# A change to a kernel

A Trainium2 kernel in raw Bass. Each change is traced through the code before it is run; then its result is given, and at the end why.

## The inputs

The reference program's inputs, by name, type and shape:

~~~text
x: float32 [2, 1024, 256]
ctx_1024: float32 [2, 64, 256]
mask_Bx1x1xS2_ff0: float32 [2, 1, 1, 64]
L0_attn_fwd_norm: float32 [256]
L0_attn_fwd_inproj: float32 [1024, 256]
L0_attn_fwd_convw: float32 [512, 4]
L0_attn_fwd_convb: float32 [512]
L0_attn_fwd_xproj: float32 [96, 512]
L0_attn_fwd_dtw: float32 [512, 64]
L0_attn_fwd_dtb: float32 [512]
L0_attn_fwd_Alog: float32 [512, 16]
L0_attn_fwd_Dp: float32 [512]
L0_attn_fwd_outproj: float32 [256, 512]
L0_attn_bwd_norm: float32 [256]
L0_attn_bwd_inproj: float32 [1024, 256]
L0_attn_bwd_convw: float32 [512, 4]
L0_attn_bwd_convb: float32 [512]
L0_attn_bwd_xproj: float32 [96, 512]
L0_attn_bwd_dtw: float32 [512, 64]
L0_attn_bwd_dtb: float32 [512]
L0_attn_bwd_Alog: float32 [512, 16]
L0_attn_bwd_Dp: float32 [512]
L0_attn_bwd_outproj: float32 [256, 512]
L0_attn_normf: float32 [256]
L0_xattn_Wq: float32 [256, 256]
L0_xattn_Wk: float32 [256, 256]
L0_xattn_Wv: float32 [256, 256]
L0_xattn_Wo: float32 [256, 256]
L0_ffn_ln1_g: float32 [256]
L0_ffn_ln1_b: float32 [256]
L0_ffn_ln2_g: float32 [256]
L0_ffn_ln2_b: float32 [256]
L0_ffn_w_qkv: float32 [256, 768]
L0_ffn_w_o: float32 [256, 256]
L0_ffn_w_gate: float32 [256, 8]
L0_ffn_w1: float32 [8, 256, 1024]
L0_ffn_b1: float32 [8, 1024]
L0_ffn_w2: float32 [8, 1024, 256]
L0_ffn_b2: float32 [8, 256]
L1_attn_norm_w: float32 [256]
L1_attn_in_proj_w: float32 [1024, 256]
L1_attn_conv_w: float32 [512, 1, 4]
L1_attn_conv_b: float32 [512]
L1_attn_x_proj_w: float32 [48, 512]
L1_attn_dt_proj_w: float32 [512, 16]
L1_attn_dt_proj_b: float32 [512]
L1_attn_A_log: float32 [512, 16]
L1_attn_D: float32 [512]
L1_attn_out_proj_w: float32 [256, 512]
L1_xattn_Wq: float32 [256, 256]
L1_xattn_bq: float32 [256]
L1_xattn_Wk: float32 [256, 256]
L1_xattn_bk: float32 [256]
L1_xattn_Wv: float32 [256, 256]
L1_xattn_bv: float32 [256]
L1_xattn_Wo: float32 [256, 256]
L1_xattn_bo: float32 [256]
L1_ffn_cn_w1: float32 [256, 256]
L1_ffn_cn_b1: float32 [256]
L1_ffn_cn_w2: float32 [256, 128]
L1_ffn_cn_b2: float32 [128]
L1_ffn_cn_w3: float32 [128, 64]
L1_ffn_cn_b3: float32 [64]
L1_ffn_cn_w4: float32 [64, 1]
L1_ffn_cn_b4: float32 [1]
L1_ffn_gc_w1: float32 [256, 128]
L1_ffn_gc_b1: float32 [128]
L1_ffn_gc_w2: float32 [128, 64]
L1_ffn_gc_b2: float32 [64]
L1_ffn_gc_w3: float32 [64, 1]
L1_ffn_gc_b3: float32 [1]
L1_ffn_adaptive_range: float32 [1]
~~~

## The kernel

This version passes the check below. Parts that the changes do not touch are left out, as marked.

~~~python
from contextlib import ExitStack
import concourse.bass as bass
from concourse import mybir
F32 = mybir.dt.float32
BF16 = mybir.dt.bfloat16
ACT = mybir.ActivationFunctionType
ALU = mybir.AluOpType
AX = mybir.AxisListType
P = 128
B, S, D = 2, 1024, 256
T = B * S
KD = D // P
CH = 512
NCH = T // CH
# ... lines 15 to 24 left out
        self.nc, self.ctx, self.dram = nc, ctx, dram
# ... lines 26 to 31 left out
        self.core, self.stack = core, ExitStack()
# ... lines 33 to 40 left out
        core = self.core
# ... lines 42 to 45 left out
        for sem in self.sems:
            core.nc.gpsimd.sem_clear(sem)
        core.cleared += self.sems
    def sb(self, name, shape, dt=F32):
        return self.stack.enter_context(self.core.nc.sbuf_tensor(self.tag + name, shape, dt))
    def psum(self, name, shape, dt=F32):
        return self.stack.enter_context(self.core.nc.psum_tensor(self.tag + name, shape, dt))
    def sem(self, name):
        self.sems.append(self.core.nc.alloc_semaphore(self.tag + name))
        return self.sems[-1]
# ... lines 56 to 60 left out
def tok(c, n=1):
    return bass.ds(c * CH, n * CH)
def start(core, consts):
    nc = core.nc
    with core.scope() as s:
# ... lines 66 to 74 left out
        def _(dve):
            dve.memset(ones[:], 1.0 / D)
# ... lines 77 to 87 left out
def norm(core, consts, src, dst, center, weight=None, bias=None, add_to=None, prefetch=()):
    with core.scope() as s:
        psum = s.psum("stat", [P, 2 * NCH, CH])
        square = s.sb("square", [P, KD, T])
# ... lines 92 to 131 left out
        def _(dve):
            if center:
                for c in range(NCH):
                    dve.wait_ge(mean_ready, c + 1)
                    cs = slice(c * CH, (c + 1) * CH)
                    dve.tensor_tensor(dst[:, :, cs], src[:, :, cs],
                                      psum[:, c, :].unsqueeze(1).to_broadcast([P, KD, CH]),
                                      ALU.subtract).then_inc(centered, 1)
            for c in range(NCH):
                cs = slice(c * CH, (c + 1) * CH)
                dve.wait_ge(rstd_ready, c + 1)
                if weight is None:
                    dve.tensor_tensor(dst[:, :, cs], body[:, :, cs],
                                      rstd[:, c, :].unsqueeze(1).to_broadcast([P, KD, CH]),
# ... lines 146 to 151 left out
                if bias is not None:
                    for k in range(KD):
                        dve.wait_ge(scaled, KD * c + k + 1)
                        dve.tensor_scalar(dst[:, k, cs], dst[:, k, cs], bias[:, k:k + 1], None, ALU.add)\
# ... lines 156 to 160 left out
        def _(act):
# ... lines 162 to 166 left out
            for c in range(NCH):
                act.wait_ge(var_ready, c + 1)
                act.activation(rstd[:, c, :], psum[:, c + NCH, :], ACT.Ln, bias=consts["eps"][:, 0:1])\
# ... lines 170 to 180 left out
def mixers(core, consts, xn, res, x, runs, post, source=None):
    dram = core.dram
    CHUNKS = [(r, b, c) for r in range(len(runs)) for b in range(B) for c in range(BCH)]
# ... lines 184 to 186 left out
    with core.scope() as s:
# ... lines 188 to 190 left out
        w_out = s.sb("w_out", [P, EB, D])
# ... lines 192 to 464 left out
        def _(dve):
# ... lines 466 to 478 left out
            def keep(g, i):
# ... lines 480 to 484 left out
                else:
                    dve.tensor_copy(state[:, i - 1:i + 1].unsqueeze(2), psum[:, at - 1:at + 1, CH - 1:CH]).then_inc(kept, 1)
# ... lines 487 to 501 left out
            def center(c):
                dve.wait_ge(ln_mean, c + 1)
                dve.tensor_tensor(res[:, :, at(c)], x[:, :, at(c)], stat(c, 0).unsqueeze(1).to_broadcast([P, KD, CH]),
                                  ALU.subtract).then_inc(ln_centered, 1)
            def scale_xn(c):
                dve.wait_ge(rms_rstd_ready, c + 1)
                dve.tensor_tensor(xn[:, :, at(c)], res[:, :, at(c)],
                                  rms_rstd[c % 2].unsqueeze(1).to_broadcast([P, KD, CH]), ALU.mult).then_inc(xn_ready, 1)
# ... lines 510 to 547 left out
        def _(act):
# ... lines 549 to 553 left out
            def rms_of(c):
# ... lines 555 to 557 left out
                act.activation(rms_rstd[c % 2], stat(c, 1), ACT.Ln, bias=consts["eps"][:, 1:2], scale=1.0 + EPS)\
# ... lines 559 to 561 left out
            def ln_of(c):
                if c >= 2:
                    act.wait_ge(res_ready, KD * (c - 1))
                act.activation(ln_rstd[c % 2], stat(c, 1), ACT.Ln, bias=consts["eps"][:, 0:1]).then_inc(ln_log, 1)
                act.wait_ge(ln_log, c + 1)
                act.activation(ln_rstd[c % 2], ln_rstd[c % 2], ACT.Exp, scale=-0.5).then_inc(ln_rstd_ready, 1)
            def silu_conv(m):
                w = tile["conv", 0, m]
                act.wait_ge(work_ready[w % 2], w // 2 + 1)
                act.activation(u[:, 0, m, :], bank(w), ACT.Silu, bias=cols[0][:, 0, m:m + 1])\
# ... lines 572 to 578 left out
            def store_conv(g, m):
# ... lines 580 to 583 left out
                act.activation(u[:, g % 2, m, :], bank(w), ACT.Identity, bias=cols[CHUNKS[g][0]][:, 0, m:m + 1])\
# ... lines 585 to 605 left out
            def store_steps(g, m):
                w, bias = tile["dt", g, m], cols[CHUNKS[g][0]][:, 1, m:m + 1]
                act.wait_ge(work_ready[w % 2], w // 2 + 1)
                act.activation(dt[:, g % 2, m, :], bank(w), ACT.Abs, bias=bias)
                act.activation(relu[:, m, :], bank(w), ACT.Relu, bias=bias).then_inc(work_free[w % 2], 1)
# ... lines 611 to 614 left out
            def soft_log(g):
                act.wait_ge(soft_step, g + 1)
                act.activation(dt[:, g % 2, :, :], dt[:, g % 2, :, :], ACT.Ln, bias=consts["one"][:, 0:1])\
# ... lines 618 to 627 left out
            def log_var(g):
                w = tile["var", g, 0]
                act.wait_ge(work_ready[w % 2], w // 2 + 1)
                act.activation(rstd[g % 2], bank(w), ACT.Ln, bias=consts["eps"][:, 0:1]).then_inc(work_free[w % 2], 1)
# ... lines 632 to 813 left out
HD = D // H
SK = 64
QT = S // P
HB = P // HD
PAIRS = H // 2
def cross_attention(core, consts, name, x, causal):
    dram = core.dram
    with core.scope() as s:
        w = s.sb("w", [P, 4, KD, D])
        bias = s.sb("bias", [P, 3, KD])
        v_bias = s.sb("v_bias", [1, D])
        ctx = s.sb("ctx", [P, KD, B, 2, SK])
        pick = s.sb("pick", [P, KD, P])
        h = s.sb("h", [P, KD, T])
        q = s.sb("q", [P, KD, T])
# ... lines 829 to 842 left out
        banks = s.psum("banks", [P, 8, CH])
# ... lines 844 to 881 left out
        def _(sp):
# ... lines 883 to 886 left out
            sp.dma_start(bias[:], dram[name + "_bias"]).then_inc(bias_loaded, 16)
# ... lines 888 to 899 left out
        def _(pe):
# ... lines 901 to 907 left out
            def values_of():
                pe.wait_ge(v_loaded, 2 * 16)
                pe.wait_ge(made, 2)
                for b in range(B):
                    for k in range(KD):
                        pe.matmul(banks[:, SC + 1, b * D:(b + 1) * D], ctx[:, k, b, :, :].rearrange("p c s -> p (c s)"),
                                  w[:, 2, k, :], start=(k == 0), stop=False)
                    mm = pe.matmul(banks[:, SC + 1, b * D:(b + 1) * D], ones_row[:], v_bias[:], start=False, stop=True)
# ... lines 916 to 953 left out
            def rows(c, p):
# ... lines 955 to 975 left out
                if late_here:
                    pe.wait_ge(mask_ready, 1)
                    for r in range(HH):
                        mm = pe.matmul(banks[:, SC + r, 0:KD * P], consts["identb"][:],
                                       late[:, 0:SK].unsqueeze(1).to_broadcast([P, 2 * KD, SK]),
                                       start=False, stop=True)
                if not causal:
# ... lines 983 to 985 left out
                    for r in range(HH):
                        mm = pe.matmul(banks[:, SC + r, :], ones3[r * VW:r * VW + 3, :],
                                       maskb[r * VW:r * VW + 3, b, :].unsqueeze(1).to_broadcast([3, 4 * KD, SK]),
# ... lines 989 to 1081 left out
        def _(dve):
            def center(c):
                dve.wait_ge(mean_ready, c + 1)
                dve.tensor_tensor(h[:, :, at(c)], x[:, :, at(c)],
                                  stat_bank(c, 0).unsqueeze(1).to_broadcast([P, KD, CH]), ALU.subtract)\
                   .then_inc(centered, 1)
            def scale(c):
                dve.wait_ge(rstd_ready, c + 1)
                dve.tensor_tensor(h[:, :, at(c)], h[:, :, at(c)],
                                  rstd[:, c % 2, :].unsqueeze(1).to_broadcast([P, KD, CH]), ALU.mult)\
# ... lines 1092 to 1108 left out
            def add(c, m):
                dve.wait_ge(out_ready, KD * c + m + 1)
                xs = x[:, m, at(c)]
                dve.scalar_tensor_tensor(out=xs, in0=banks[:, GB + m, :], scalar=bias[:, 2, m:m + 1], in1=xs,
                                         op0=ALU.add, op1=ALU.add).then_inc(added, 1)
            dve.memset(ones_row[:], 1.0).then_inc(made, 1)
            dve.tensor_copy(ones_pair[:], consts["pair_mask"][:].unsqueeze(2).to_broadcast([P, 2, HD])).then_inc(made, 1)
# ... lines 1116 to 1137 left out
            for b in range(B):
                for hb in range(KD):
                    dve.tensor_tensor(kd[:, b, hb, :, :],
                                      keys[:, hb, b * SK:(b + 1) * SK].unsqueeze(1).to_broadcast([P, HB, SK]),
                                      consts["head_mask"][:].unsqueeze(2).to_broadcast([P, HB, SK]),
                                      ALU.mult).then_inc(kd_ready, 1)
            dve.wait_ge(v_ready, 1)
            for b in range(B):
                for j in range(2):
                    last = dve.tensor_scalar(
                        vd[:, b, :, j, :],
                        banks[:, SC + 1, b * D:(b + 1) * D].rearrange("p (g j e) -> p g j e", j=2, e=HD)[:, :, j, :],
# ... lines 1150 to 1170 left out
        def _(act):
# ... lines 1172 to 1176 left out
            def log_var(c):
# ... lines 1178 to 1180 left out
                act.activation(rstd[:, c % 2, :], stat_bank(c, 1), ACT.Ln, bias=consts["eps"][:, 0:1]).then_inc(log_ready, 1)
# ... lines 1182 to 1184 left out
            def store_q(c):
                for m in range(KD):
                    act.wait_ge(q_ready, KD * c + m + 1)
                    act.activation(q[:, m, at(c)], banks[:, GB + m, :], ACT.Identity, bias=bias[:, 0, m:m + 1])\
# ... lines 1189 to 1194 left out
            def exp_scores(c, k):
                b = c // BCH
                for half in range(2):
# ... lines 1198 to 1204 left out
                    else:
                        act.activation(to, scores, ACT.Exp, scale=HD ** -0.5, bias=key_cols[:, b:b + 1])\
# ... lines 1207 to 1226 left out
            for m in range(KD):
                act.activation(keys[:, m, :], banks[:, SC, m * P:(m + 1) * P], ACT.Identity, bias=bias[:, 1, m:m + 1])\
# ... lines 1229 to 1248 left out
        def _(pool):
# ... lines 1250 to 1259 left out
            def spread_max(c, i):
# ... lines 1261 to 1264 left out
                pool.tensor_copy(spread[:, i, :, 0:H], nmax[:, i % 2, :].unsqueeze(1).to_broadcast([P, HH, H]))\
# ... lines 1266 to 1290 left out
E = 8
F = 1024
FB = F // P
def self_attention(core, consts, x, h, res, lns):
    dram = core.dram
    with core.scope() as s:
        w_qk = s.sb("w_qk", [P, KD, 2 * D])
        w_v = s.sb("w_v", [P, KD, D])
        w_o = s.sb("w_o", [P, KD, D])
# ... lines 1300 to 1316 left out
        banks = s.psum("banks", [P, 8, CH])
# ... lines 1318 to 1338 left out
        qk_d = core.nc.dram_tensor("qk_parts", (2, PARTS, H, HD, T), BF16, kind="Internal").ap()
# ... lines 1340 to 1417 left out
        def _(pe):
# ... lines 1419 to 1450 left out
            def values(p):
# ... lines 1452 to 1460 left out
                for t in range(2 * p, 2 * p + 2):
                    for k in range(KD):
                        mm = pe.matmul(banks[:, V_BANKS[p], t % 2 * D:(t % 2 + 1) * D], h[:, k, t * P:(t + 1) * P],
# ... lines 1464 to 1592 left out
            with pe.Fori(0, NCH // 2) as c2:
                for j in range(2):
                    for m in range(KD):
                        pe.wait_ge(out_free, c2 * 4 + 2 * j + m + 1)
                        for k in range(KD):
                            mm = pe.matmul(banks[:, 2 * j + m, :], w_o[:, k, m * P:(m + 1) * P],
                                           o[:, k, bass.ds(c2 * 2 * CH + j * CH, CH)],
# ... lines 1600 to 1602 left out
        def _(dve):
            dve.sem_inc(out_free, 4)
            def center(c):
                dve.wait_ge(ln_mean, c + 1)
                dve.tensor_tensor(res[:, :, tok(c)], x[:, :, tok(c)],
                                  banks[:, MEANS[c], :].unsqueeze(1).to_broadcast([P, KD, CH]),
# ... lines 1609 to 1654 left out
            def norm_heads(q, half):
# ... lines 1656 to 1661 left out
                dve.tensor_tensor(on[:, t0:t0 + QT // 2, g * HH:(g + 1) * HH, :], m[:, :, :, 0:HD],
                                  rden[:, half].to_broadcast([P, QT // 2, HH, HD]), ALU.mult).then_inc(misc_read, 1)
# ... lines 1664 to 1707 left out
            with dve.Fori(0, NCH // 2) as c2:
                for j in range(2):
                    for m in range(KD):
                        dve.wait_ge(res_ready, KD * NCH)
                        dve.wait_ge(out_ready, c2 * 4 + 2 * j + m + 1)
                        r = res[:, m, bass.ds(c2 * 2 * CH + j * CH, CH)]
                        dve.tensor_tensor(r, banks[:, 2 * j + m, :], r, ALU.add).then_inc(out_free, 1)
        @block.scalar
        def _(act):
# ... lines 1717 to 1721 left out
            def rstd_of(c):
# ... lines 1723 to 1725 left out
                act.activation(rstd[:, c % 2, 0, :], banks[:, VARS[c], :], ACT.Ln, bias=consts["eps"][:, 1:2],
# ... lines 1727 to 1731 left out
                act.activation(rstd[:, c % 2, 1, :], banks[:, VARS[c], :], ACT.Ln, bias=consts["eps"][:, 0:1])\
# ... lines 1733 to 1802 left out
        def _(pool):
# ... lines 1804 to 1806 left out
                pool.tensor_tensor(parts[:, c % 2, 2, m, :], rest[:, m % 2, :], parts[:, c % 2, 1, m, :], ALU.subtract)\
                    .then_inc(split3, 1)
            def scale_res(c):
                pool.wait_ge(h_ready, KD * (c + 1))
                pool.wait_ge(res_rstd, c + 1)
                for k in range(KD):
                    pool.tensor_tensor(res[:, k, tok(c)], res[:, k, tok(c)], rstd[:, c % 2, 1, :], ALU.mult)\
                        .then_inc(res_ready, 1)
            pool.memset(v[:, :, :, HD + 1:VW], 0.0).then_inc(pads_made, 1)
            pool.memset(v[:, :, :, HD:HD + 1], 1.0).then_inc(pads_made, 1)
            for c in range(NCH):
                for m in range(4):
                    last_part(c, m)
                if c + 1 < NCH:
                    scale_res(c)
            pool.wait_ge(split3, 4 * NCH)
            pool.memset(stack_k[STACK:STACK + PARTS, 0, :, :], 1.0).then_inc(ones_made, 1)
            pool.wait_ge(ones_made, 1)
            scale_res(NCH - 1)
            pool.wait_ge(res_ready, KD * NCH)
# ... lines 1827 to 1838 stand in the diff
        NT = B * QT
# ... lines 1840 to 1847 stand in the diff
        nmax, total, inv, top, top_inv = (col[:, n, :].unsqueeze(2) for n in range(5))
        pair_cmp = s.sb("pair_cmp", [P, NT, E, E])
# ... lines 1850 to 1856 stand in the diff
        high, low = s.sb("high", [P, NP]), s.sb("low", [P, NP])
        low_hot = s.sb("low_hot", [P, NP, P], BF16)
        high_hot = s.sb("high_hot", [P, NP, 3, NR], BF16)
        source, empty, shift = s.sb("source", [P, NR]), s.sb("empty", [P, NR]), s.sb("shift", [P, NR])
        token = s.sb("token", [P, NR], mybir.dt.int32)
        target = s.sb("target", [P, NR], mybir.dt.int32)
# ... lines 1863 to 1877 stand in the diff
        lg = banks[:, 6, 0:NT * E].rearrange("p (t e) -> p t e", e=E)
        ranks = banks[:, 6, NT * E:2 * NT * E]
        totals = banks[:, 6, 2 * NT * E:3 * NT * E]
        flat = banks[0:E, 0:4, :]
        held = banks[:, 7, 0:3 * NR].rearrange("p (v r) -> p v r", v=3)
        ht_d = core.nc.dram_tensor("moe_in_rows", (T, D), F32, kind="Internal").ap()
        ys_d = core.nc.dram_tensor("moe_out_rows", (2 * T + NB * NSL, D), F32, kind="Internal").ap()
        step, exp_done, logits_ready = s.sem("step"), s.sem("exp_done"), s.sem("logits_ready")
        logits_made, logits_kept, ht_stored = s.sem("logits_made"), s.sem("logits_kept"), s.sem("ht_stored")
        high_ready, high_done, low_ready, held_ready = (s.sem("high_ready"), s.sem("high_done"), s.sem("low_ready"),
                                                        s.sem("held_ready"))
        turned_ready, ht_ready = s.sem("turned_ready"), s.sem("ht_ready")
# ... lines 1890 to 1897 stand in the diff
                                                       s.sem("hidden_ready"))
        down_ready, ys_ready = s.sem("down_ready"), s.sem("ys_ready")
        rows_loaded = [s.sem(f"rows_loaded{c}") for c in range(NCH)]
        bias_ready, half_ready, y_ready, y_turned, added = (s.sem("bias_ready"), s.sem("half_ready"), s.sem("y_ready"),
                                                            s.sem("y_turned"), s.sem("added"))
        summed = s.sem("summed")
# ... lines 1904 to 1910 stand in the diff
                      .then_inc(rows_loaded[c], 16)
        @block.sync
# ... lines 1913 to 1930 stand in the diff
            pe.wait_ge(loaded, len(routing) * 16)
            for c in range(NCH):
                for k in range(KD):
                    mm = pe.matmul(flat[:, c, :], w_gate[:, k, :], h[:, k, c * CH:(c + 1) * CH],
                                   start=(k == 0), stop=(k == KD - 1))
                mm.then_inc(logits_made, 1)
            for t in range(NT):
                pe.wait_ge(logits_kept, t // 4 + 1)
                mm = pe.transpose(lg[:, t, :], gate_t[:, t * P:(t + 1) * P], consts["ident"][0:E, 0:E])
            mm.then_inc(logits_ready, 1)
            for t in range(NT):
                if t >= 4 and t % 2 == 0:
                    pe.wait_ge(ht_ready, t // 2 - 1)
                for k in range(KD):
                    mm = pe.transpose(turned[:, t % 4, k * P:(k + 1) * P], h[:, k, t * P:(t + 1) * P],
                                      consts["ident"][:])
                if t % 2:
                    mm.then_inc(turned_ready, 1)
            pe.wait_ge(mask_ready, 1)
            by_expert = mask.rearrange("p t e -> p e t")
            pe.matmul(ranks, ahead[:, 0, :], by_expert, start=True, stop=True)
            pe.matmul(totals, ahead[:, 1, :], by_expert, start=True, stop=True)\
              .then_inc(counted, 1)
            pe.wait_ge(gate_ready, 1)
            for t in range(NT):
                mm = pe.transpose(flat[:, t // 4, t % 4 * P:(t % 4 + 1) * P], gate[:, t, :], consts["ident"][:])
            mm.then_inc(flat_ready, 1)
            for i in range(NP):
                if i % 8 == 0:
                    pe.wait_ge(low_ready, i // 8 + 1)
                if i == 0:
                    pe.wait_ge(high_done, 2)
                mm = pe.matmul(held.rearrange("p v r -> p (v r)"), low_hot[:, i, :],
                               high_hot[:, i, :, :].rearrange("p v r -> p (v r)"), start=(i == 0), stop=(i == NP - 1))
            mm.then_inc(held_ready, 1)
# ... lines 1966 to 2002 stand in the diff
            turn(1)
            first(0)
            for b in range(NB):
                if b + 1 < NB:
                    first(b + 1)
                if b + 2 < NB:
                    turn(b + 2)
                second(b)
            def bias(t2):
                if t2 >= 2:
                    pe.wait_ge(half_ready, 2 * t2 - 2)
                for t in (2 * t2, 2 * t2 + 1):
                    mm = pe.matmul(turned[:, t % 4, :], gate_t[:, t * P:(t + 1) * P], b2[:], start=True, stop=True)
                mm.then_inc(bias_ready, 1)
            pe.wait_ge(xt_ready, NB)
            for t2 in range(2):
                bias(t2)
            for t in range(NT):
                pe.wait_ge(y_ready, t + 1)
# ... lines 2022 to 2027 left out
                if t % 2 and t + 4 < NT:
                    bias(t // 2 + 2)
        @block.vector
        def _(dve):
# ... lines 2032 to 2036 left out
            def wide(v):
                return v.to_broadcast([P, NT, E])
# ... lines 2039 to 2042 left out
            dve.wait_ge(exp_done, 1)
            link(dve.tensor_reduce(total, prob, AX.X, ALU.add))
            link(dve.reciprocal(inv, total))
            link(dve.tensor_tensor(prob, prob, wide(inv), ALU.mult))
            dve.wait_ge(loaded, len(routing) * 16)
            for i in range(E):
                own = prob[:, :, i:i + 1]
                if i:
                    last = dve.tensor_tensor(pair_cmp[:, :, i, 0:i], prob[:, :, 0:i], own.to_broadcast([P, NT, i]), ALU.is_ge)
                if i + 1 < E:
                    last = dve.tensor_tensor(pair_cmp[:, :, i, i + 1:E], prob[:, :, i + 1:E],
                                             own.to_broadcast([P, NT, E - 1 - i]), ALU.is_gt)
            link(last)
            link(dve.tensor_reduce(rank, pair_cmp[:], AX.X, ALU.add))
            dve.tensor_scalar(mask, rank, 1.5, None, ALU.is_lt).then_inc(mask_ready, 1)
            link(dve.scalar_tensor_tensor(out=kept, in0=rank, scalar=1.5, in1=prob, op0=ALU.is_lt, op1=ALU.mult))
            link(dve.tensor_reduce(top, kept, AX.X, ALU.add))
            link(dve.reciprocal(top_inv, top))
            dve.tensor_tensor(gate, kept, wide(top_inv), ALU.mult).then_inc(gate_ready, 1)
            dve.wait_ge(counted, 1)
# ... lines 2063 to 2070 stand in the diff
            link(dve.tensor_tensor_scan(blocks[:, 1, :], again[:, 1:1 + E], blocks[:, 0, :], 0.0, ALU.mult, ALU.add))
            dve.tensor_tensor(block_cmp[:], blocks[:, 1, :].unsqueeze(1).to_broadcast([P, NB, E]),
                              order[:].unsqueeze(2).to_broadcast([P, NB, E]), ALU.is_le)
            link(dve.tensor_tensor(blocks[:, 2, :], blocks[:, 1, :], blocks[:, 0, :], ALU.subtract))
            link(dve.tensor_reduce(owner_f[:].unsqueeze(2), block_cmp[:], AX.X, ALU.add))
            dve.tensor_scalar(owner[:], owner_f[:], E - 1.0, None, ALU.min).then_inc(owner_ready, 1)
            link(dve.tensor_tensor(flat_slot, flat_slot, ranks, ALU.add))
            link(dve.scalar_tensor_tensor(out=slot[:], in0=blocks[:, 2, :].unsqueeze(2).to_broadcast([P, E, NT]),
                                          scalar=float(NSL), in1=slot[:], op0=ALU.mult, op1=ALU.add))
            by_token = slot[:].rearrange("p e t -> p t e")
            for n in range(2):
                link(dve.scalar_tensor_tensor(out=picked, in0=rank, scalar=float(n), in1=by_token,
                                              op0=ALU.is_equal, op1=ALU.mult))
                link(dve.tensor_reduce(place_f[:, n, :].unsqueeze(2), picked, AX.X, ALU.add))
            places = place_f[:].rearrange("p n t -> p (n t)")
            link(dve.tensor_scalar(high[:], places, 1.0 / P, 0.5 / P - 0.5, ALU.mult, ALU.add))
            link(dve.tensor_scalar(high[:], high[:], 12582912.0, None, ALU.add))
            link(dve.tensor_scalar(high[:], high[:], -12582912.0, None, ALU.add))
            link(dve.scalar_tensor_tensor(out=low[:], in0=high[:], scalar=-float(P), in1=places, op0=ALU.mult, op1=ALU.add))
            dve.tensor_tensor(high_hot[:, :, 0, :], iota[:, 0:NR].unsqueeze(1).to_broadcast([P, NP, NR]),
                              high[:].unsqueeze(2).to_broadcast([P, NP, NR]), ALU.is_equal).then_inc(high_ready, 1)
            for i in range(0, NP, 8):
                dve.tensor_tensor(low_hot[:, i:i + 8, :], iota[:].unsqueeze(1).to_broadcast([P, 8, P]),
                                  low[:, i:i + 8].unsqueeze(2).to_broadcast([P, 8, P]), ALU.is_equal).then_inc(low_ready, 1)
            dve.wait_ge(held_ready, 1)
            link(dve.tensor_copy(source[:], held[:, 1, :]))
            link(dve.scalar_tensor_tensor(out=source[:], in0=held[:, 2, :], scalar=float(P), in1=source[:],
                                          op0=ALU.mult, op1=ALU.add))
            link(dve.tensor_scalar(shift[:], source[:], T - 0.5, -float(T), ALU.is_ge, ALU.mult))
            link(dve.tensor_tensor(shift[:], shift[:], source[:], ALU.add))
            dve.tensor_copy(token[:], shift[:]).then_inc(token_ready, 1)
            link(dve.scalar_tensor_tensor(out=empty[:], in0=held[:, 0, :], scalar=0.5, in1=part[:, 1:1 + NR],
                                          op0=ALU.is_lt, op1=ALU.mult))
            link(dve.tensor_tensor(source[:], empty[:], source[:], ALU.add))
            dve.tensor_copy(target[:], source[:]).then_inc(target_ready, 1)
            dve.wait_ge(gate_ready, 1)
            for n in range(2):
                link(dve.scalar_tensor_tensor(out=picked, in0=rank, scalar=float(n), in1=gate,
                                              op0=ALU.is_equal, op1=ALU.mult))
                link(dve.tensor_reduce(share[:, n, :].unsqueeze(2), picked, AX.X, ALU.add))
            def keep_columns(b):
# ... lines 2112 to 2124 stand in the diff
            for b in range(NB):
                if b + 2 < NB:
                    keep_columns(b + 2)
                if 1 <= b <= KD:
                    dve.tensor_tensor(x[:, b - 1, :], x[:, b - 1, :], res[:, b - 1, :], ALU.add).then_inc(summed, 1)
                keep_rows(b)
            dve.wait_ge(summed, KD)
            for t in range(NT):
                if t % 4 == 0:
                    dve.wait_ge(rows_loaded[t // 4], 32)
                dve.wait_ge(bias_ready, t // 2 + 1)
                if t >= 4:
                    dve.wait_ge(y_turned, t - 3)
                dve.scalar_tensor_tensor(out=half_y[:, t % 2, :], in0=rows_in[:, 0, t, :],
                                         scalar=share[:, 0, t:t + 1], in1=turned[:, t % 4, :],
                                         op0=ALU.mult, op1=ALU.add).then_inc(half_ready, 1)
                dve.wait_ge(half_ready, t + 1)
                dve.scalar_tensor_tensor(out=y[:, t % 4, :], in0=rows_in[:, 1, t, :],
                                         scalar=share[:, 1, t:t + 1], in1=half_y[:, t % 2, :],
                                         op0=ALU.mult, op1=ALU.add).then_inc(y_ready, 1)
                if t % 4 == 3:
                    g = t // 4
                    dve.wait_ge(y_turned, t + 1)
                    xv = x[:, :, g * CH:(g + 1) * CH]
                    dve.tensor_tensor(xv, xv, banks[:, 2 * (g % 2):2 * (g % 2) + 2, :], ALU.add).then_inc(added, 1)
        @block.scalar
# ... lines 2151 to 2158 stand in the diff
            act.wait_ge(step, 2)
            act.activation(prob, shifted, ACT.Exp).then_inc(exp_done, 1)
            for t2 in range(NT // 2):
                act.wait_ge(turned_ready, t2 + 1)
                act.activation(ht[:, 2 * t2:2 * t2 + 2, :], turned[:, 2 * (t2 % 2):2 * (t2 % 2) + 2, :], ACT.Copy)\
                   .then_inc(ht_ready, 1)
# ... lines 2165 to 2171 stand in the diff
            for b in range(NB):
                for f in range(FB):
                    if f % 2 == 0:
# ... lines 2175 to 2200 stand in the diff
                               iota[:, 0:NP].unsqueeze(2).to_broadcast([P, NP, NR]), ALU.mult).then_inc(high_done, 1)
            pool.wait_ge(ht_stored, NCH * 16)
            pool.wait_ge(token_ready, 1)
            for b in range(XR):
                gather(b)
            pool.wait_ge(target_ready, 1)
            for b in range(NB):
                if b + XR < NB:
                    gather(b + XR)
                scatter(b)
def coupling(core, consts, r, x, out):
    dram = core.dram
    CYCLES = 3
    with core.scope() as s:
        w1 = s.sb("w1", [P, KD, D])
        w2 = s.sb("w2", [P, KD, P])
        w3 = s.sb("w3", [P, 64])
        w4 = s.sb("w4", [64, 2])
        b12 = s.sb("b12", [P, 3])
        b3 = s.sb("b3", [64, 1])
# ... lines 2221 to 2230 left out
        h1 = s.sb("h1", [P, KD, T])
        h2 = s.sb("h2", [P, T])
        h3 = s.sb("h3", [64, T])
        tf = s.sb("tf", [P, T])
# ... lines 2235 to 2243 left out
        LOADS = ((w1, "c_w1"), (w2, "c_w2"), (w3, "c_w3"), (w4, "c_w4"), (b12, "c_b12"), (b3, "c_b3"),
# ... lines 2245 to 2257 left out
        def _(pe):
            def first(n, m):
# ... lines 2260 to 2263 left out
                for q in range(KD):
                    mm = pe.matmul(psum[:, 2 * (n % 2) + m, :], w1[:, q, m * P:(m + 1) * P], r[:, q, part(n)],
                                   start=(q == 0), stop=(q == KD - 1))
                mm.then_inc(m1, 1)
            def second(n):
# ... lines 2269 to 2271 left out
                for q in range(KD):
                    mm = pe.matmul(psum[:, 4 + n % 2, :], w2[:, q, :], h1[:, q, part(n)], start=(q == 0), stop=(q == KD - 1))
# ... lines 2274 to 2313 left out
        def _(act):
            def store_first(n, m):
                act.wait_ge(m1, n * KD + m + 1)
                act.activation(h1[:, m, part(n)], psum[:, 2 * (n % 2) + m, :], ACT.Gelu, bias=b12[:, m:m + 1]).then_inc(a1, 1)
            def store_second(n):
                act.wait_ge(m2, n + 1)
                act.activation(h2[:, part(n)], psum[:, 4 + n % 2, :], ACT.Gelu, bias=b12[:, 2:3]).then_inc(a2, 1)
            def store_third(n):
                act.wait_ge(m3, n + 1)
                act.activation(h3[:, part(n)], psum[0:64, 6, :], ACT.Gelu, bias=b3[:, 0:1]).then_inc(a3, 1)
            def store_fourth(n):
# ... lines 2325 to 2327 left out
                act.activation(tf[:, part(n)], psum[:, 7, :], ACT.Tanh, bias=one_each[:, 0:1], scale=0.5).then_inc(a4, 1)
# ... lines 2329 to 2334 left out
            act.activation(gh1[:], psum[:, 7, 0:B], ACT.Gelu, bias=gb[:, 0:1], scale=1.0 / S).then_inc(g_done, 1)
            store_second(0)
            act.wait_ge(g_ready, 2)
            act.activation(gh2[:], psum[0:64, 7, 0:B], ACT.Gelu, bias=gb[0:64, 1:2]).then_inc(g_done, 1)
            store_first(1, 0)
            act.wait_ge(g_ready, 3)
            act.activation(gf[:], psum[:, 7, 0:B], ACT.Tanh, bias=one_each[:, 1:2], scale=0.5).then_inc(g_done, 1)
# ... lines 2342 to 2354 left out
        def _(dve):
# ... lines 2356 to 2362 left out
            dve.tensor_copy(w4b[:], w4[:].unsqueeze(2).to_broadcast([64, 2, P])).then_inc(made, 1)
# ... lines 2364 to 2370 left out
            for y in range(CYCLES):
                for c in range(NCH):
# ... lines 2373 to 2379 left out
                    dve.tensor_tensor(twist[:, c % 2, :, :], rc, t.unsqueeze(1).to_broadcast([P, KD, CH]),
# ... lines 2381 to 2388 left out
def cols(a, n):
    return a.reshape(n, P).T
def rows(a):
    return a.reshape(-1, P, a.shape[-1]).transpose(1, 0, 2)
def mamba_arrays(name, inproj, xproj, dtw, outproj, convw, convb, dtb, skip, alog, rank):
    import numpy as np
    x = np.zeros((XD, EI), np.float32)
    x[0:rank] = xproj[0:rank]
    taps = np.zeros((P, EB * TAPS, P), np.float32)
    taps[np.arange(P), :, np.arange(P)] = convw.reshape(EB, P, TAPS).transpose(1, 0, 2).reshape(P, EB * TAPS)
    x[BC0:XD] = xproj[rank:].reshape(2, NS, EI).transpose(1, 0, 2).reshape(2 * NS, EI)
    return {
        f"{name}_in": rows(inproj.T), f"{name}_x": rows(x.T), f"{name}_dt": dtw.T,
        f"{name}_out": rows(outproj.T),
# ... lines 2403 to 2406 left out
def xattn_arrays(name, i, p, transposed, biased):
    import numpy as np
    w = [i[p + k].T if transposed else i[p + k] for k in ("Wq", "Wk", "Wv", "Wo")]
    none = np.zeros(D, np.float32)
# ... lines 2411 to 2413 left out
def layout(i):
    a = {"xT": rows(i["x"].reshape(T, D).T)}
# ... lines 2416 to 2420 left out
    a |= mamba_arrays("m1", i[p + "in_proj_w"], i[p + "x_proj_w"], i[p + "dt_proj_w"], i[p + "out_proj_w"],
                      i[p + "conv_w"], i[p + "conv_b"], i[p + "dt_proj_b"], i[p + "D"], i[p + "A_log"], 16)
    import numpy as np
    a |= xattn_arrays("x0", i, "L0_xattn_", True, False)
    a |= xattn_arrays("x1", i, "L1_xattn_", False, True)
    a["ctxT"] = rows(i["ctx_1024"].reshape(B * SK, D).T).reshape(P, KD, B, SK)
    a["key_mask"] = i["mask_Bx1x1xS2_ff0"].reshape(1, B, SK)
    f = "L0_ffn_"
    qkv = i[f + "w_qkv"].reshape(D, 3, H, HD)
    a["a0_qk"] = rows(qkv[:, 0:2].reshape(D, 2 * D))
    a["a0_v"] = rows(qkv[:, 2].reshape(D, D))
    a["a0_o"] = rows(i[f + "w_o"])
    tri = np.where(np.arange(P)[None] > np.arange(P)[:, None], np.float32(-1e30), np.float32(0))
    a["tri"] = np.stack([tri, tri.T], 1)
    a["lns"] = np.stack([cols(i[f + n], KD) for n in ("ln1_g", "ln1_b", "ln2_g", "ln2_b")], 1)
    a["moe_gate"] = rows(i[f + "w_gate"])
    a["moe_w1"] = np.stack([np.concatenate([rows(i[f + "w1"][e]).reshape(P, KD * F), i[f + "b1"][e].reshape(FB, P).T], 1)
                            for e in range(E)])
    a["moe_w2"] = np.stack([rows(i[f + "w2"][e]).reshape(P, FB * D) for e in range(E)])
    a["moe_b2"] = i[f + "b2"]
# ... lines 2441 to 2447 stand in the diff
                                   1).astype(np.float32)
    a["moe_ahead"] = np.stack([np.triu(np.ones((P, P), np.float32), 1), np.ones((P, P), np.float32)], 1)
    g = "L1_ffn_"
    a["c_w1"], a["c_w2"], a["c_w3"] = rows(i[g + "cn_w1"]), rows(i[g + "cn_w2"]), i[g + "cn_w3"]
    a["c_w4"] = np.concatenate([i[g + "gc_w3"], i[g + "cn_w4"]], 1)
    a["c_b12"] = np.concatenate([cols(i[g + "cn_b1"], KD), cols(i[g + "cn_b2"], 1)], 1)
    a["c_b3"] = i[g + "cn_b3"][:, None]
    a["g_w1"], a["g_w2"] = rows(i[g + "gc_w1"]), i[g + "gc_w2"]
    gb = np.zeros((P, 2), np.float32)
    gb[:, 0], gb[0:64, 1] = i[g + "gc_b1"], i[g + "gc_b2"]
    a["g_b"] = gb
    each = np.empty((P, 4), np.float32)
    each[:, 0], each[:, 1], each[:, 2] = i[g + "cn_b4"], i[g + "gc_b3"], i[g + "adaptive_range"]
    each[:, 3] = np.where(np.arange(P) < P // 2, 1, -1)
    a["c_each"] = each
    part = np.arange(P)
    a["head_mask"] = (part[:, None] // HD == np.arange(HB)).astype(np.float32)
    a["pair_mask"] = (part[:, None] // SK == np.arange(2)).astype(np.float32)
    key = np.arange(SK)
    never = np.float32(-1e30)
    a["late"] = np.concatenate([np.where(key[None] > part[:, None], never, np.float32(0)),
                                np.where(part[:, None] % SK > part[None], never, np.float32(0))], 1)
    a["key_cols"] = np.tile(i["mask_Bx1x1xS2_ff0"].reshape(B, SK).T, (2, 1))
    head = 4 * (part // 32)[:, None, None] + KD * np.arange(KD)[None, :, None] + (part // SK)[None, None, :]
    a["pick"] = (part[:, None, None] % 32 == head).astype(np.float32)
# ... lines 2473 to 2475 left out
def program(nc, dram, out, stages=range(6)):
    with ExitStack() as ctx:
        core = Core(nc, ctx, dram)
        def sb(name, shape, dt=F32):
            return ctx.enter_context(nc.sbuf_tensor(name, shape, dt))
        x = sb("x", [P, KD, T])
# ... lines 2482 to 2487 left out
        if 0 in stages:
            with core.scope() as s:
                res = s.sb("res", [P, KD, T])
                xn = s.sb("xn", [P, KD, T])
# ... lines 2492 to 2495 left out
        if 2 in stages:
            with core.scope() as s:
                lns = s.sb("lns", [P, 4, KD])
                res = s.sb("res", [P, KD, T])
                h = s.sb("h", [P, KD, T])
                self_attention(core, consts, x, h, res, lns)
                loaded = s.sem("loaded")
                routing = {key: s.sb(key, dram["moe_" + key].shape)
                           for key in ("gate", "b2", "before", "again", "sizes", "order", "ahead", "iota", "part")}
                norm(core, consts, res, h, True, weight=lns[:, 2, :], bias=lns[:, 3, :],
                     prefetch=[(t[:], dram["moe_" + key], loaded) for key, t in routing.items()])
                experts(core, consts, h, res, x, routing, loaded)
        if 3 in stages:
            with core.scope() as s:
                res = s.sb("res", [P, KD, T])
                xn = s.sb("xn", [P, KD, T])
# ... lines 2512 to 2514 left out
        if 5 in stages:
            with core.scope() as s:
                h = s.sb("h", [P, KD, T])
                norm(core, consts, x, h, True)
                coupling(core, consts, h, x, out)
def kernel(**inputs):
# ... lines 2521 to 2525 left out
    dram = {k: nc.dram_tensor(f"in_{k}", v.shape, mybir.dt.from_np(v.dtype), kind="ExternalInput").ap()
            for k, v in arrays.items()}
    out = nc.dram_tensor("out", (P, KD, T), F32, kind="ExternalOutput").ap()
# ... lines 2529 to 2531 left out
    return np.ascontiguousarray(y.transpose(1, 0, 2).reshape(D, T).T).reshape(B, S, D)
~~~

## The check

Each version is built for the chip and then run in the instruction-level simulator with its race detector on. The run must end, and the outputs must be finite and agree with the reference within bounds. A version can fail by a data race, a semaphore race, a deadlock, NaN or inf, wrong values, a read of memory that it has not written, or a refusal by the build. The simulator fills memory that was never written with NaN and refuses most reads of bytes that still belong to an earlier tile.

## Change 1, to the kernel above

~~~diff
--- before.py
+++ after.py
@@ -1827,12 +1827,15 @@
             for slot in range(1, SLOTS):
                 pool.memset(stack_k[STACK:STACK + PARTS, slot, :, :], 1.0).then_inc(ones_made, 1)
                 pool.wait_ge(ones_made, slot + 1)
-NSL = 256
+NSL = 128
+HS = NSL // P
+SIZES = T // NSL
+WR = 3
 NB = (2 * T + E * (NSL - 1)) // NSL
 W1ROW = KD * F + FB
 W2ROW = FB * D
 NR = NB * NSL // P
-XR = 3
+XR = 4
 def experts(core, consts, h, res, x, routing, loaded):
     dram = core.dram
     with core.scope() as s:
@@ -1840,8 +1843,8 @@
         NP = 2 * NT
         w_gate, b2, before, again, sizes, order, ahead, iota, part = (
             routing[key] for key in ("gate", "b2", "before", "again", "sizes", "order", "ahead", "iota", "part"))
-        w1 = s.sb("w1", [P, 2, W1ROW])
-        w2 = s.sb("w2", [P, 2, W2ROW])
+        w1 = s.sb("w1", [P, WR, W1ROW])
+        w2 = s.sb("w2", [P, WR, W2ROW])
         small = s.sb("small", [P, 8, NT, E])
         shifted, prob, rank, kept, gate, picked, mask, count = (small[:, n] for n in range(8))
         col = s.sb("col", [P, 5, NT])
@@ -1850,7 +1853,7 @@
         slot = s.sb("slot", [P, E, NT])
         blocks = s.sb("blocks", [P, 3, E])
         block_cmp = s.sb("block_cmp", [P, NB, E])
-        size_cmp = s.sb("size_cmp", [P, E, E])
+        size_cmp = s.sb("size_cmp", [P, E, SIZES])
         owner_f = s.sb("owner_f", [P, NB])
         owner = s.sb("owner", [P, NB], mybir.dt.int32)
         place_f = s.sb("place_f", [P, 2, NT])
@@ -1863,15 +1866,15 @@
         share = s.sb("share", [P, 2, NT])
         ht = s.sb("ht", [P, NT, D])
         gate_t = s.sb("gate_t", [E, T])
-        xs = s.sb("xs", [P, XR, 2, D])
+        xs = s.sb("xs", [P, XR, HS, D])
         xt = s.sb("xt", [P, 2, KD, NSL])
         hidden = s.sb("hidden", [P, 2, FB, NSL])
-        ys = s.sb("ys", [P, 2, 2, D])
+        ys = s.sb("ys", [P, 2, HS, D])
         rows_in = s.sb("rows_in", [P, 2, NT, D])
         half_y = s.sb("half_y", [P, 2, D])
         y = s.sb("y", [P, 4, D])
         banks = s.psum("banks", [P, 8, CH])
-        up = banks[:, 0:4, :].rearrange("p b (f t) -> p (b f) t", f=2)
+        up = banks[:, 0:4, :].rearrange("p (r b) (f t) -> p r (b f) t", r=2, f=4)
         turned = banks[:, 4:6, :].rearrange("p b (f t) -> p (b f) t", f=2)
         xs_t = banks[:, 4:6, :]
         down = banks[:, 6:8, :]
@@ -1890,8 +1893,8 @@
         mask_ready, counted, gate_ready, flat_ready, gate_stored = (
             s.sem("mask_ready"), s.sem("counted"), s.sem("gate_ready"), s.sem("flat_ready"), s.sem("gate_stored"))
         owner_ready, token_ready, target_ready = s.sem("owner_ready"), s.sem("token_ready"), s.sem("target_ready")
-        w1_loaded = [s.sem("w1_loaded0"), s.sem("w1_loaded1")]
-        w2_loaded = [s.sem("w2_loaded0"), s.sem("w2_loaded1")]
+        w1_loaded = [s.sem(f"w1_loaded{n}") for n in range(WR)]
+        w2_loaded = [s.sem(f"w2_loaded{n}") for n in range(WR)]
         xs_loaded = [s.gather_sem(f"xs_loaded{n}") for n in range(XR)]
         ys_stored = [s.gather_sem("ys_stored0"), s.gather_sem("ys_stored1")]
         xs_turned, xt_ready, up_ready, hidden_ready = (s.sem("xs_turned"), s.sem("xt_ready"), s.sem("up_ready"),
@@ -1904,7 +1907,7 @@
         block = s.block()
         def load_results(engine, n):
             for parity in range(2):
-                engine.wait_ge(ys_stored[parity], (NB + 1 - parity) // 2 * 32)
+                engine.wait_ge(ys_stored[parity], (NB + 1 - parity) // 2 * 16 * HS)
             for c in range(NCH):
                 engine.dma_start(rows_in[:, n, 4 * c:4 * c + 4, :],
                                  ys_d[n * T + c * CH:n * T + (c + 1) * CH, :].rearrange("(t p) d -> p t d", p=P))\
@@ -1913,18 +1916,18 @@
         def _(sp):
             def load_first(b):
                 e = sp.value_load(owner[0:1, b:b + 1], min_val=0, max_val=E - 1)
-                sp.dma_start(w1[:, b % 2, :], dram["moe_w1"][bass.ds(e, 1), :, :].rearrange("e p w -> (e p) w"))\
-                  .then_inc(w1_loaded[b % 2], 16)
+                sp.dma_start(w1[:, b % WR, :], dram["moe_w1"][bass.ds(e, 1), :, :].rearrange("e p w -> (e p) w"))\
+                  .then_inc(w1_loaded[b % WR], 16)
             for c in range(NCH):
                 sp.wait_ge(ht_ready, 2 * c + 2)
                 sp.dma_start(ht_d[c * CH:(c + 1) * CH, :].rearrange("(t p) d -> p t d", p=P), ht[:, 4 * c:4 * c + 4, :])\
                   .then_inc(ht_stored, 16)
             sp.wait_ge(owner_ready, 1)
-            for b in range(2):
+            for b in range(WR):
                 load_first(b)
-            for b in range(NB - 2):
+            for b in range(NB - WR):
                 sp.wait_ge(hidden_ready, (b + 1) * FB)
-                load_first(b + 2)
+                load_first(b + WR)
             load_results(sp, 0)
         @block.tensor
         def _(pe):
@@ -1966,37 +1969,37 @@
             pe.wait_ge(gate_stored, 1)
             pe.wait_ge(ht_ready, NT // 2)
             def turn(b):
-                pe.wait_ge(xs_loaded[b % XR], (b // XR + 1) * 32)
+                pe.wait_ge(xs_loaded[b % XR], (b // XR + 1) * 16 * HS)
                 if b >= 2:
                     pe.wait_ge(xt_ready, b - 1)
                 for k in range(KD):
-                    for half in range(2):
+                    for half in range(HS):
                         mm = pe.transpose(xs_t[:, b % 2, k * NSL + half * P:k * NSL + (half + 1) * P],
                                           xs[:, b % XR, half, k * P:(k + 1) * P], consts["ident"][:])
                 mm.then_inc(xs_turned, 1)
             def first(b):
                 pe.wait_ge(xt_ready, b + 1)
-                pe.wait_ge(w1_loaded[b % 2], (b // 2 + 1) * 16)
+                pe.wait_ge(w1_loaded[b % WR], (b // WR + 1) * 16)
                 for f in range(FB):
-                    if b and f % 2 == 0:
-                        pe.wait_ge(hidden_ready, (b - 1) * FB + f + 2)
+                    if b >= 2 and f % 2 == 0:
+                        pe.wait_ge(hidden_ready, (b - 2) * FB + f + 2)
                     for k in range(KD):
-                        mm = pe.matmul(up[:, f, :], w1[:, b % 2, k * F + f * P:k * F + (f + 1) * P], xt[:, b % 2, k, :],
+                        mm = pe.matmul(up[:, b % 2, f, :], w1[:, b % WR, k * F + f * P:k * F + (f + 1) * P], xt[:, b % 2, k, :],
                                        start=(k == 0), stop=(k == KD - 1))
                     if f % 2:
                         mm.then_inc(up_ready, 1)
             def second(b):
-                pe.wait_ge(w2_loaded[b % 2], (b // 2 + 1) * 16)
+                pe.wait_ge(w2_loaded[b % WR], (b // WR + 1) * 16)
                 pe.wait_ge(hidden_ready, (b + 1) * FB)
                 if b >= 2:
                     pe.wait_ge(ys_ready, b - 1)
                 elif b:
                     pe.wait_ge(target_ready, 1)
-                for half in range(2):
+                for half in range(HS):
                     for f in range(FB):
                         mm = pe.matmul(down[:, b % 2, half * D:(half + 1) * D],
                                        hidden[:, b % 2, f, half * P:(half + 1) * P],
-                                       w2[:, b % 2, f * D:(f + 1) * D],
+                                       w2[:, b % WR, f * D:(f + 1) * D],
                                        start=(f == 0), stop=(f == FB - 1))
                 mm.then_inc(down_ready, 1)
             turn(0)
@@ -2063,8 +2066,8 @@
             running = count.rearrange("p t e -> p (t e)")
             link(dve.tensor_tensor_scan(running, again[:], totals, 0.0, ALU.mult, ALU.add))
             by_tile = running.rearrange("p (e t) -> p e t", e=E)
-            dve.tensor_tensor(size_cmp[:], by_tile[:, :, NT - 1:NT].to_broadcast([P, E, E]),
-                              sizes[:].unsqueeze(1).to_broadcast([P, E, E]), ALU.is_gt)
+            dve.tensor_tensor(size_cmp[:], by_tile[:, :, NT - 1:NT].to_broadcast([P, E, SIZES]),
+                              sizes[:].unsqueeze(1).to_broadcast([P, E, SIZES]), ALU.is_gt)
             flat_slot = slot[:].rearrange("p e t -> p (e t)")
             link(dve.tensor_tensor(flat_slot, running, totals, ALU.subtract))
             link(dve.tensor_reduce(blocks[:, 0, :].unsqueeze(2), size_cmp[:], AX.X, ALU.add))
@@ -2112,13 +2115,13 @@
                 dve.wait_ge(xs_turned, b + 1)
                 if b >= 2:
                     dve.wait_ge(up_ready, (b - 1) * (FB // 2))
-                dve.tensor_copy(xt[:, b % 2, :, :], xs_t[:, b % 2, :].rearrange("p (k t) -> p k t", k=KD))\
+                dve.tensor_copy(xt[:, b % 2, :, :], xs_t[:, b % 2, 0:KD * NSL].rearrange("p (k t) -> p k t", k=KD))\
                    .then_inc(xt_ready, 1)
             def keep_rows(b):
                 dve.wait_ge(down_ready, b + 1)
                 if b >= 2:
-                    dve.wait_ge(ys_stored[b % 2], b // 2 * 32)
-                dve.tensor_copy(ys[:, b % 2, :, :], down[:, b % 2, :].rearrange("p (s d) -> p s d", s=2))\
+                    dve.wait_ge(ys_stored[b % 2], b // 2 * 16 * HS)
+                dve.tensor_copy(ys[:, b % 2, :, :], down[:, b % 2, 0:HS * D].rearrange("p (s d) -> p s d", s=HS))\
                    .then_inc(ys_ready, 1)
             for b in range(2):
                 keep_columns(b)
@@ -2151,8 +2154,8 @@
         def _(act):
             def load_second(b):
                 e = act.value_load(owner[0:1, b:b + 1], min_val=0, max_val=E - 1)
-                act.dma_start(w2[:, b % 2, :], dram["moe_w2"][bass.ds(e, 1), :, :].rearrange("e p w -> (e p) w"))\
-                  .then_inc(w2_loaded[b % 2], 16)
+                act.dma_start(w2[:, b % WR, :], dram["moe_w2"][bass.ds(e, 1), :, :].rearrange("e p w -> (e p) w"))\
+                  .then_inc(w2_loaded[b % WR], 16)
             for c in range(NCH):
                 act.wait_ge(logits_made, c + 1)
                 act.activation(gate_t[:, c * CH:(c + 1) * CH], flat[:, c, :], ACT.Copy).then_inc(logits_kept, 1)
@@ -2165,7 +2168,7 @@
             act.wait_ge(flat_ready, 1)
             act.activation(gate_t[:], flat.rearrange("e c t -> e (c t)"), ACT.Copy).then_inc(gate_stored, 1)
             act.wait_ge(owner_ready, 1)
-            for b in range(2):
+            for b in range(WR):
                 load_second(b)
             act.wait_ge(high_ready, 1)
             act.activation(high_hot[:, :, 1, :], high_hot[:, :, 0, :], ACT.Copy, scale=part[:, 0:1]).then_inc(high_done, 1)
@@ -2175,26 +2178,26 @@
                         act.wait_ge(up_ready, b * (FB // 2) + f // 2 + 1)
                     if f == 0 and b >= 2:
                         act.wait_ge(down_ready, b - 1)
-                    act.activation(hidden[:, b % 2, f, :], up[:, f, :], ACT.Gelu_apprx_tanh,
-                                   bias=w1[:, b % 2, KD * F + f:KD * F + f + 1]).then_inc(hidden_ready, 1)
-                if 1 <= b < NB - 1:
+                    act.activation(hidden[:, b % 2, f, :], up[:, b % 2, f, :], ACT.Gelu_apprx_tanh,
+                                   bias=w1[:, b % WR, KD * F + f:KD * F + f + 1]).then_inc(hidden_ready, 1)
+                if 1 <= b < NB + 1 - WR:
                     act.wait_ge(down_ready, b)
-                    load_second(b + 1)
+                    load_second(b - 1 + WR)
             load_results(act, 1)
         @block.gpsimd
         def _(pool):
             def gather(b):
                 if b >= XR:
                     pool.wait_ge(xs_turned, b - XR + 1)
-                for half in range(2):
+                for half in range(HS):
                     pool.indirect_dma_start(out=xs[:, b % XR, half, :], out_offset=None, in_=ht_d,
-                                            in_offset=bass.IndirectOffsetOnAxis(ap=token[:, 2 * b + half:2 * b + half + 1], axis=0))\
+                                            in_offset=bass.IndirectOffsetOnAxis(ap=token[:, HS * b + half:HS * b + half + 1], axis=0))\
                         .then_inc(xs_loaded[b % XR], 16)
             def scatter(b):
                 pool.wait_ge(ys_ready, b + 1)
-                for half in range(2):
+                for half in range(HS):
                     pool.indirect_dma_start(out=ys_d,
-                                            out_offset=bass.IndirectOffsetOnAxis(ap=target[:, 2 * b + half:2 * b + half + 1], axis=0),
+                                            out_offset=bass.IndirectOffsetOnAxis(ap=target[:, HS * b + half:HS * b + half + 1], axis=0),
                                             in_=ys[:, b % 2, half, :], in_offset=None).then_inc(ys_stored[b % 2], 16)
             pool.wait_ge(high_ready, 1)
             pool.tensor_tensor(high_hot[:, :, 2, :], high_hot[:, :, 0, :],
@@ -2441,7 +2444,7 @@
     a["moe_before"] = np.broadcast_to(np.tril(np.ones((E, E), np.float32), -1), (P, E, E))
     first = (np.arange(E * B * QT) % (B * QT) == 0)
     a["moe_again"] = np.broadcast_to(np.where(first, np.float32(0), np.float32(1)), (P, E * B * QT))
-    a["moe_sizes"] = np.broadcast_to(np.arange(E, dtype=np.float32) * NSL, (P, E))
+    a["moe_sizes"] = np.broadcast_to(np.arange(SIZES, dtype=np.float32) * NSL, (P, SIZES))
     a["moe_order"] = np.broadcast_to(np.arange(NB, dtype=np.float32), (P, NB))
     a["moe_iota"] = np.broadcast_to(np.arange(P, dtype=np.float32), (P, P))
     a["moe_part"] = np.concatenate([np.arange(P)[:, None], 2 * T + np.arange(NB * NSL).reshape(NR, P).T],
~~~

### Trace

1. The hunks in order.
- Constants: NSL 256→128, HS=1, SIZES=16, WR=3, XR 3→4. NB=(4096+1016)//128=39 (was 23) and NR=39 (was 46).
- `w1` and `w2` rings: 2→3 slots.
- `size_cmp`: [P,8,8]→[P,8,16].
- `xs`, `ys` and `up`: `xs` [P,4,1,256], `ys` [P,2,1,256], while `up` becomes a two-way ring in banks 0-3 with four 128-column pieces per bank.
- `w1_loaded` and `w2_loaded`: three semaphores each. `load_results` counts 16*HS.
- SP: prologue of 3 loads, then `load_first(b + WR)`.
- PE: `turn`, `first` and `second` re-indexed; the `hidden_ready` wait in `first` moves from b-1 to b-2.
- DVE: `size_cmp` width, and the `keep_columns` and `keep_rows` slices.
- ACT: three w2 loads, `up[:, b % 2, f, :]`, and `load_second(b - 1 + WR)`.
- Pool: one gather and one scatter per block. Host: `moe_sizes` has 16 columns.

2. Does SBUF still fit? Bytes per partition, stage 2:
- x, res and h: 49152; lns 32; routing 64+1024+256+512+64+156+1024+512+160=3772. Running sum 52956.
- w1 24672 and w2 24576: 102204.
- small 4096, col 320, pair_cmp 4096, slot 512, blocks 96, block_cmp 1248, size_cmp 512: 113084.
- owner_f and owner 312, place_f 128, high and low 256: 113780.
- low_hot 8192, high_hot 7488, five NR columns 780, share 128: 130368.
- ht 16384, gate_t 8192, xs 4096, xt 2048, hidden 8192, ys 2048: 171328.
- rows_in 32768, half_y 2048, y 4096: 210240.

The Trainium skill's SBUF page gives about 208 KiB usable, so by that figure about 2,600 bytes are left for consts and padding. The consts lines are left out. The named ones (`ident`, `identb`, ones, eps, masks) come to roughly 1.3 KiB if they have the natural shapes. Growth against the passing version is 1560 bytes. It is tight, but no overflow is shown.

3. Is 39 blocks enough, and does `size_cmp` count right? The sum of ceil(n_e/128) is at most (4096+8*127)/128, so at most 39. One expert holds at most 2048 tokens, and `count > 128*j` for j=0..15 gives ceil(n/128) up to 16. `owner` is capped by `E - 1.0`. `high` stays below 39=NR, and `held` needs 117 columns of bank 7. `part` has 1+39 columns built with `reshape(NR, P)`, and `ys_d` has 4096+4992 rows. The routing closes.

4. The w1 ring. SP loads b=0,1,2, then for b=0..35 waits `(b + 1) * FB` and loads b+3; the last is 38. Block 3 goes to slot 0 after `hidden_ready` 8, when both the matmuls and the ACT bias reads of block 0 are over. PE waits `(b // WR + 1) * 16`: b=3 needs 32 on semaphore 0, and b=38 needs 208 on semaphore 2. Slot 2 gets b=2,5,…,38, which is 13 loads and 208. One DMA is in flight per semaphore, so no foreign increment can meet a wait.

5. The w2 ring. ACT, at b=1..36, waits `down_ready` b and loads b+2, so block 3 replaces block 0 after `second(0)` and the last load is 38. Could this deadlock? At b=1 ACT needs `second(0)`, which follows `first(1)` and `turn(2)` on PE. `first(1)` needs no hidden wait, and `second(0)` needs hidden 8, already produced. At b=36 ACT needs `second(35)`, which comes after `first(36)`, whose `hidden_ready` waits reach only block 34. No cycle.

6. Gathers and scatters. The first four gathers fill slots 0-3. `gather(4)` waits `xs_turned` 1, and PE waits 32 for b=4 on slot 0. `keep_rows(2)` waits `ys_stored[0]` 16, which is one scatter. The final counts are 20*16 for even and 19*16 for odd blocks, matching b=0..38. Closed by `b // 2 * 16 * HS`.

7. xt and turning. `turn(b)` writes bank 4+b%2 after `xt_ready` b-1. `keep_columns(b)` waits `up_ready` (b-1)*4, so `first(b-2)` is done. The slice `0:KD * NSL` is 256 columns, all written by the two transposes. `down` uses columns 0:256 of bank 6 or 7, all written. `second(1)` still waits `target_ready` before overwriting `held`.

8. `up` across blocks. `up[:, r, f, :]` lies in bank 2r+f//4, at column 128*(f%4). Does `first(2)` touch bank 0 while ACT is still on block 0? Its f=0 wait asks only `hidden_ready` 2, but bank 0 also holds f=2 and f=3. PE has by then run `second(0)`, which waited `(b + 1) * FB`=8, so block 0 has been read whole. The same holds for b=38, after `second(36)`. Closed by PE program order.

9. `up` inside one block. PE runs f=0 and f=1, and `if f % 2: mm.then_inc(up_ready, 1)` gives `up_ready`=1. It then goes on to f=2. For b=0 and b=1 the loop has no hidden wait. For b>=2 the wait is `(b - 2) * FB + f + 2`, about an older block. ACT, at b=0 f=0, passes `up_ready` 1 and reads `up[:, 0, 0, :]`, which is bank 0 columns 0:128. PE meanwhile writes f=2 into bank 0 columns 256:384. Does anything order these two? No `hidden_ready` count of block 0 is awaited by PE before f=2.

10. The old geometry, for comparison: 256 columns per f put two pieces in a bank, so `up_ready` came when a bank was complete, and PE's next pair was in the next bank. The pair-wise signal was therefore bank-wise. Now a bank holds f=0..3, and the signal comes half-way through it.

11. Is that access a fault when the columns are disjoint? The Trainium skill's PSUM page says two engines at once in one bank and 32-partition quadrant collide even at disjoint columns, and that the hardware does not arbitrate. All 128 partitions are used by both, so the quadrants coincide. The start flag of f=2 clears only written bits and leaves f=0 and f=1 data, so byte values alone would be right; the fault is the unordered bank access.

12. How often? In block 0, f=2 is next on PE right after f=1, while ACT is released by that same f=1. In bank 1, f=6 stands likewise against the reads of f=4 and f=5. It recurs in each of 39 blocks.

13. Remaining places. The shapes with HS=1 (`ys`, `down`) agree: [P,1,256] on both sides. `value_load` runs 39 times on SP and 39 on ACT instead of 23; the printed lines do not show the register supply, so nothing rests on it. The new `up` view groups banks and pieces at strides 512 and 128, which merge into one dimension.

14. Weighing. Rings, counts and routing close. One fault is found: PE's writes of f=2,3 (and 6,7) and ACT's reads of f=0,1 (and 4,5) share a PSUM bank with nothing between them, first in block 0. It stands on any schedule as a missing order, and the issue order makes overlap likely. What could spare it is a race detector that compares bytes alone. The forecast is a race on a PSUM bank.

Verdict before the run: it fails with a data race (chance of passing: 30 in 100).

### Result

The version failed with a data race.

~~~text
PsumBankConflict: PSUM bank conflict (core 0): Activation READ(s8_banks) and the earlier PE WRITE(s8_banks) both use PSUM bank 0, partitions 0-31, and nothing orders them: the earlier instruction is PE instruction #3292 and engine Activation is only synchronized with PE instructions through #3288.
Prior Instruction I-16284 :  PE Matmult out=[dt.float32@s8_banks_set+384:[[4096, 128], [1, 128]]] in=[dt.float32@s8_xt_set+128:[[512, 128], [1, 128]], dt.float32@s8_w1_set+1408:[[6168, 128], [1, 128]]] start_tensor_calc=False stop_tensor_calc=True tile_size=(128, 128) tile_position=(0, 0)  update:S[s8_up_ready]++1
Current Instruction I-18277 : ACT Activation wait:S[s8_up_ready]>=1 out=[dt.float32@s8_hidden_set:[[2048, 128], [1, 128]]] in=[dt.float32@s8_banks_set:[[4096, 128], [1, 128]], dt.float32@s8_w1_set+2048:[[6168, 128], [1, 1]], 1, 0] func=ActivationFunctionType.Gelu_apprx_tanh  update:S[s8_hidden_ready]++1
~~~

## Trying a fix

Step 9 found this. PE #3292 is block 0's f=3, k=1 matmul (`banks` +384); #3288, four earlier, ends f=1. Activation, waiting `up_ready`>=1, reads f=0 in bank 0. Its wait must count the bank's second pair, leaving `up_ready` increments and DVE's counts unchanged.

~~~diff
--- before.py
+++ after.py
@@ -2176,5 +2176,5 @@
                 for f in range(FB):
                     if f % 2 == 0:
-                        act.wait_ge(up_ready, b * (FB // 2) + f // 2 + 1)
+                        act.wait_ge(up_ready, b * (FB // 2) + f // 4 * 2 + 2)
                     if f == 0 and b >= 2:
                         act.wait_ge(down_ready, b - 1)
~~~

ACT now waits for 2 before f=0..3 and 4 before f=4..7 of block 0, and 4 more per block, so each bank is fully written first. No deadlock follows: `first(b)` waits only on hidden pieces of block b-2. The reverse order holds, since `second(b - 2)` awaits all eight pieces before `first(b)`. Space is unchanged. The remaining risk is a later fault that this conflict hid, in rings or left-out lines. Chance of passing: 88 in 100.

The patched version passed the check.

The pass confirms that waiting for the second pair orders ACT behind each bank's last write; the patched version was not run on a chip. It cures the fault and gives up ACT's reading of a pair during the same bank's next pair. "Must count" is too strong: the signal could move, with its counts. "Waits only on hidden pieces" is false: `first(b)` also waits for `xt_ready` and `w1_loaded`, neither needing ACT's reads of block b.

## Why change 1 failed

The deciding rule, from the Trainium skill's PSUM page, goes by bank and 32-partition quadrant: two engines must be ordered there even when their columns are disjoint. Before the change a pair filled its bank, so the same signal came after the bank's last write.

A chip would be harmed wherever the accesses overlap, which is likely but not run: the page measured an error and wrong data for TensorE writes against ScalarE reads.

The trace in hindsight. Steps 8 and 9 decided it and hold: an older block's reads are over through `second`, while inside one block nothing holds PE back from the bank that ACT reads.

The failing run settles the doubt in step 14: the detector judges by bank, not by bytes alone. That the build went through settles step 2's space question and step 13's register question. Step 2's "roughly 1.3 KiB" for consts was a guess over left-out lines. The patched version passed with the rings, counts and routing of steps 3 to 7 unchanged, so no second fault showed.

To carry over. When a change shrinks the pieces in a PSUM tile, recount how many pieces share a bank. For each read, check every write by another engine to the same bank and 32-partition quadrant, whatever its columns: either the read waits for that write, or the write waits for the read.
